# A change to a kernel

A Trainium2 kernel in Tile for eight cores. Each change is traced through the code before it is run; then its result is given, and at the end why.

## The inputs

From the reference program:

~~~python
kernel_name = 'mk_xattn_ffn_d1_seqx_r4_f427bd'
~~~

The reference program's inputs, by name, type and shape, before any split over the cores:

~~~text
x: bfloat16 [16, 128, 256]
ctx_1024: bfloat16 [16, 128, 256]
L0_xattn_wq: bfloat16 [256, 256]
L0_xattn_bq: bfloat16 [256]
L0_xattn_wk: bfloat16 [256, 256]
L0_xattn_bk: bfloat16 [256]
L0_xattn_wv: bfloat16 [256, 256]
L0_xattn_bv: bfloat16 [256]
L0_ffn_Wg: bfloat16 [256, 8]
L0_ffn_bg: bfloat16 [8]
L0_ffn_W1: bfloat16 [8, 256, 1024]
L0_ffn_b1: bfloat16 [8, 1024]
L0_ffn_W2: bfloat16 [8, 1024, 256]
L0_ffn_b2: bfloat16 [8, 256]
~~~

## The kernel

This version passes the check below.

~~~python
import contextlib
import itertools
import concourse.bass as bass
import concourse.tile as tile
from concourse import dve_ops
from concourse import mybir
from concourse.libnrt import (
    PhysicalAddress,
    get_dma_mask_from_physical,
    logical_to_physical_core_id,
)
F32 = mybir.dt.float32
BF16 = mybir.dt.bfloat16
I32 = mybir.dt.int32
U32 = mybir.dt.uint32
ALU = mybir.AluOpType
ACT = mybir.ActivationFunctionType
AX = mybir.AxisListType
ENG = mybir.EngineType
NE = 8
WIN = 256
def input_shard_spec():
    cores = ("core_a", "core_b", "hbm")
    return {"x": (cores, None, None), "ctx_1024": (cores, None, None)}
def kernel(tc, ins, outs):
    nc = tc.nc
    out = outs[0]
    x_d, ctx_d = ins["x"], ins["ctx_1024"]
    nosync = mybir.DependencyInfo(
        mybir.DependencyClass.NoSync, mybir.DependencyReason.DATA
    )
    def after(inst, dep):
        tc.add_manual_dep(inst.ins, dep.ins.name, nosync, reason="shape register")
    with contextlib.ExitStack() as st:
        cst = st.enter_context(tc.sbuf_pool(name="cst", bufs=1))
        wrk = st.enter_context(tc.sbuf_pool(name="wrk", bufs=1))
        st.enter_context(tc.manual_schedule(engines={ENG.PE, ENG.Activation, ENG.DVE}))
        def sb(shape, dt, name):
            return cst.tile(shape, dt, name=name)
        def tmp(shape, name, dt=F32):
            return wrk.tile(shape, dt, name=name)
        kpn = "(k p) n -> p k n"
        x_sb = sb([128, 2, 256], BF16, "x_sb")
        nc.sync.dma_start(x_sb[:], x_d[:, :, :].rearrange("b t d -> t b d"))
        c_sb = sb([128, 2, 256], BF16, "c_sb")
        nc.scalar.dma_start(c_sb[:], ctx_d[:, :, :].rearrange("b t d -> t b d"))
        wkn = sb([128, 2, 256], BF16, "wkn")
        nc.sync.dma_start(wkn[:], ins["L0_xattn_wk"][:, :].rearrange(kpn, p=128))
        wqn = sb([128, 2, 256], BF16, "wqn")
        nc.scalar.dma_start(wqn[:], ins["L0_xattn_wq"][:, :].rearrange(kpn, p=128))
        nc.scalar.preload_act_table(ACT.Exp)
        wv = sb([128, 2, 256], BF16, "wv")
        nc.sync.dma_start(wv[:], ins["L0_xattn_wv"][:, :].rearrange(kpn, p=128))
        bv_b = sb([128, 256], BF16, "bv_b")
        nc.sync.dma_start(bv_b[:], ins["L0_xattn_bv"][:].partition_broadcast(128))
        wg_bf = sb([128, 2, 8], BF16, "wg_bf")
        for k in range(2):
            nc.sync.dma_start(
                wg_bf[:, k, :],
                ins["L0_ffn_Wg"][:, :].rearrange("(g k q) n -> k g q n", g=4, k=2)[k],
            )
        bg_b = sb([128, 8], BF16, "bg_b")
        nc.sync.dma_start(bg_b[:], ins["L0_ffn_bg"][:].partition_broadcast(128))
        b1n = sb([128, 128], BF16, "b1n")
        nc.scalar.dma_start(
            b1n[0:64, :], ins["L0_ffn_b1"][:, :].rearrange("e (a p) -> (e a) p", p=128)
        )
        w1 = [sb([128, 2, 1024], BF16, f"w1_{e}") for e in range(NE)]
        w2 = [sb([128, 8, 256], BF16, f"w2_{e}") for e in range(NE)]
        for e in range(NE):
            nc.sync.dma_start(w1[e][:], ins["L0_ffn_W1"][e, :, :].rearrange(kpn, p=128))
        for e in range(NE):
            nc.sync.dma_start(w2[e][:], ins["L0_ffn_W2"][e, :, :].rearrange(kpn, p=128))
        ident = sb([128, 128], BF16, "ident")
        nc.gpsimd.memset(ident[:], 0.0)
        nc.gpsimd.affine_select(
            out=ident[:], in_=ident[:], compare_op=ALU.not_equal, fill=1.0, base=0,
            pattern=[[-1, 128]], channel_multiplier=1,
        )
        bqrow = sb([128, 16, 32], BF16, "bqrow")
        nc.vector.memset(bqrow[:], 0.0)
        nc.gpsimd.dma_start(
            bqrow[0:1, :, 0:16], ins["L0_xattn_bq"][:].rearrange("(o h d) -> o h d", o=1, d=16)
        )
        warm_w = sb([128, 512], BF16, "warm_w")
        nc.vector.memset(warm_w[:], 0.5)
        mhalf = sb([128, 2], F32, "mhalf")
        nc.gpsimd.memset(mhalf[:], -0.5)
        wk = sb([128, 2, 16, 32], BF16, "wk")
        wq = sb([128, 2, 16, 32], BF16, "wq")
        nc.vector.memset(wk[:], 0.0)
        nc.vector.memset(wq[:], 0.0)
        ones = sb([128, 128], BF16, "ones")
        nc.vector.memset(ones[:], 1.0)
        negm = [[sb([128, 4, 32], BF16, f"negm{b}{p}") for p in range(2)] for b in range(2)]
        for b in range(2):
            nc.vector.memset(negm[b][0][:], 0.0)
            nc.gpsimd.memset(negm[b][1][:], 0.0)
        kc = sb([1, 4], I32, "kc")
        for i, v in enumerate((1, WIN, 2, 4)):
            nc.gpsimd.memset(kc[0:1, i:i + 1], v)
        v_sb = sb([128, 2, 16, 17], BF16, "v_sb")
        nc.gpsimd.memset(v_sb[:, :, :, 16:17], 1.0)
        selm = sb([128, 4, 4], BF16, "selm")
        nc.gpsimd.memset(selm[:], 0.0)
        nc.gpsimd.affine_select(
            out=selm[:], in_=selm[:], compare_op=ALU.not_equal, fill=1.0, base=0,
            pattern=[[-32, 4], [-1, 4]], channel_multiplier=1,
        )
        x1 = sb([128, 2, 256], F32, "x1")
        cT = sb([128, 2, 256], BF16, "cT")
        xT = sb([128, 2, 256], BF16, "xT")
        kT = sb([128, 2, 4, 128], BF16, "kT")
        qT = sb([128, 2, 4, 128], BF16, "qT")
        xn = sb([128, 2, 256], BF16, "xn")
        mT = sb([128, 2, 128], BF16, "mT")
        pT = sb([128, 2, 4, 4, 128], BF16, "pT")
        x1T = sb([128, 2, 2, 128], F32, "x1T")
        x2 = sb([128, 2, 256], BF16, "x2")
        lg = sb([128, 2, 8], F32, "lg")
        mask = sb([128, 2, 8], F32, "mask")
        b1T = sb([128, 64], BF16, "b1T")
        m2 = sb([128, 2, 2, 8], BF16, "m2")
        rk = sb([128, 2, 8], F32, "rk")
        nb = sb([128, 2], F32, "nb")
        mx = sb([128, 2, 8], F32, "mx")
        mi = sb([128, 2, 8], U32, "mi")
        wgc = sb([128, 2, 8], F32, "wgc")
        hv = "p k (h d) -> p k h d"
        def bs(b):
            return slice(b * 128, (b + 1) * 128)
        def loads(ap, eng, lo, hi):
            _, vals = nc.values_load_multi_w_load_instructions(
                ap, engines=[eng], min_val=lo, max_val=hi,
                skip_runtime_bounds_check_because="token counts of 256 tokens",
            )
            return vals
        with tc.psum_pool(name="pa", bufs=1, reuse_waits="tile") as pa:
            def bank(i, dt=F32):
                n = 512 if dt == F32 else 1024
                return pa.tile([128, n], dt, name=f"bank{i}", tag=f"k{i}", bufs=1)
            def keep_busy(tile_, n, heads=16):
                for _ in range(n):
                    nc.tensor.matmul(
                        tile_[:, 0:heads * 32], lhsT=warm_w[:, 0:128], rhs=warm_w[:, 0:heads * 32],
                        start=True, stop=True,
                    )
            wb = bank(7)
            keep_busy(wb, 4)
            mva = sb([128, 2, 2], F32, "mva")
            rsa = sb([128, 2], F32, "rsa")
            s6 = [tmp([128, 6], f"as{b}") for b in range(2)]
            vea = tmp([128, 2], "vea")
            def stats(b):
                nc.vector.bn_aggr(mva[:, b, :], s6[b][:])
                nc.vector.tensor_scalar(
                    vea[:, b:b + 1], mva[:, b, 1:2], 1e-5, None, op0=ALU.add
                )
                return nc.gpsimd.tensor_tensor(
                    rsa[:, b:b + 1], vea[:, b:b + 1], mhalf[:, 0:1], op=ALU.pow
                )
            def normed(b):
                nc.vector.tensor_scalar(
                    xn[:, b, :], x_sb[:, b, :], mva[:, b, 0:1], rsa[:, b:b + 1],
                    op0=ALU.subtract, op1=ALU.mult,
                )
            nc.vector.bn_stats(s6[0][:], x_sb[:, 0, :])
            stats(0)
            nc.vector.tensor_copy(wk[:, :, :, 0:16], wkn[:].rearrange(hv, d=16))
            nc.vector.bn_stats(s6[1][:], x_sb[:, 1, :])
            normed(0)
            pow1 = stats(1)
            nc.vector.tensor_copy(wq[:, :, :, 0:16], wqn[:].rearrange(hv, d=16))
            def later(inst):
                after(inst, pow1)
            identf = sb([128, 128], F32, "identf")
            later(nc.gpsimd.tensor_copy(identf[:], ident[:]))
            xb = sb([128, 2, 256], F32, "xb")
            later(nc.gpsimd.tensor_tensor(
                xb[:], x_sb[:], bv_b[:, None, :].to_broadcast([128, 2, 256]), op=ALU.add
            ))
            utri = sb([128, 128], BF16, "utri")
            later(nc.gpsimd.memset(utri[:], 0.0))
            later(nc.gpsimd.affine_select(
                out=utri[:], in_=utri[:], compare_op=ALU.is_gt, fill=1.0, base=0,
                pattern=[[-1, 128]], channel_multiplier=1,
            ))
            iota = dict(allow_small_or_imprecise_dtypes=True)
            io8 = sb([128, 8], F32, "io8")
            later(nc.gpsimd.iota(io8[:], pattern=[[1, 8]], base=0, channel_multiplier=0, **iota))
            io1 = sb([128, 256], BF16, "io1")
            later(nc.gpsimd.iota(io1[:], pattern=[[1, 256]], base=1, channel_multiplier=0, **iota))
            pm = sb([128, 2, 8, 256], BF16, "pm")
            later(nc.gpsimd.memset(pm[:, 0, :, 128:256], 0.0))
            later(nc.gpsimd.memset(b1n[64:128, :], 0.0))
            ios = sb([128, 512], BF16, "ios")
            later(nc.gpsimd.iota(ios[:], pattern=[[1, 512]], base=-256, channel_multiplier=0, **iota))
            iot = sb([128, 2], F32, "iot")
            later(nc.gpsimd.iota(iot[:], pattern=[[128, 2]], base=1, channel_multiplier=1, **iota))
            tci = sb([128, 2, 2, 2], BF16, "tci")
            for i in range(2):
                later(nc.gpsimd.tensor_copy(tci[:, :, i, 0], iot[:]))
            cwb = sb([128, 2, 128], BF16, "cwb")
            later(nc.gpsimd.memset(cwb[:], 0.0))
            b2t = sb([128, 256], BF16, "b2t")
            later(nc.gpsimd.memset(b2t[:], 0.0))
            nc.gpsimd.dma_start(b2t[0:8, :], ins["L0_ffn_b2"][:, :])
            every = [sb([128, 2, 256], BF16, f"every{r}") for r in range(1, 8)]
            for b in range(2):
                tpc = bank(b, BF16)
                tpcv = tpc[:, 0:256].rearrange("p (k n) -> p k n", k=2)
                for k in range(2):
                    nc.tensor.transpose(tpcv[:, k, :], c_sb[:, b, k * 128:(k + 1) * 128], ident[:])
                nc.scalar.copy(cT[:, :, bs(b)], tpcv)
            def proj(w, g, k):
                return w[:, k, 4 * g:4 * g + 4, :].rearrange("p h d -> p (h d)")
            def keys(b, ps, groups):
                for g in groups:
                    for k in range(2):
                        nc.tensor.matmul(
                            ps[:, g * 128:(g + 1) * 128], lhsT=proj(wk, g, k), rhs=cT[:, k, bs(b)],
                            start=k == 0, stop=k == 1,
                        )
            def flip(b, i):
                tp = bank(i, BF16)
                for k in range(2):
                    nc.tensor.transpose(
                        tp[:, k * 128:(k + 1) * 128], xn[:, b, k * 128:(k + 1) * 128], ident[:]
                    )
                nc.vector.tensor_copy(
                    xT[:, :, bs(b)], tp[:, 0:256].rearrange("p (k n) -> p k n", k=2)
                )
            def queries(b, i):
                ps = bank(i)
                for g in range(4):
                    o = ps[:, g * 128:(g + 1) * 128]
                    nc.tensor.matmul(
                        o, lhsT=bqrow[:, 4 * g:4 * g + 4, :].rearrange("p h d -> p (h d)"),
                        rhs=ones[:], start=True, stop=False,
                    )
                    for k in range(2):
                        nc.tensor.matmul(
                            o, lhsT=proj(wq, g, k), rhs=xT[:, k, bs(b)], start=False, stop=k == 1
                        )
                nc.scalar.mul(qT[:, b, :, :], ps[:].rearrange("p (g n) -> p g n", g=4), 0.25)
            def scores(b, tags, warm=0):
                sbk = [bank(t) for t in tags]
                keep_busy(sbk[0], warm)
                for g in range(4):
                    for j in range(4):
                        r = slice(32 * j, 32 * j + 16)
                        nc.tensor.matmul(
                            sbk[j][:, g * 128:(g + 1) * 128], lhsT=qT[r, b, g, :], rhs=kT[r, b, g, :],
                            start=True, stop=True,
                        )
                return sbk
            def maxes(b, p, sbk):
                for j in (2 * p, 2 * p + 1):
                    nc.vector.tensor_reduce(
                        negm[b][p][:, j, 0:4], sbk[j][:].rearrange("p (g n) -> p g n", g=4),
                        axis=AX.X, op=ALU.max, negate=True,
                    )
            def flip_max(b, p, i, copy):
                tp = bank(i, BF16)
                nc.tensor.transpose(
                    tp[:, 0:128], negm[b][p][:].rearrange("p a c -> p (a c)"), ident[:]
                )
                r = slice(64 * p, 64 * p + 64)
                copy(mT[r, b, :], tp[r, 0:128])
            def shifted(b, p, tbk, groups):
                for g in groups:
                    for i in range(2):
                        j = 2 * p + i
                        r = slice(32 * j, 32 * j + 16)
                        rr = slice(32 * j, 32 * j + 32)
                        o = tbk[i][:, g * 128:(g + 1) * 128]
                        nc.tensor.matmul(
                            o, lhsT=selm[rr, j, g:g + 1].to_broadcast([32, 128]), rhs=mT[rr, b, :],
                            start=True, stop=False,
                        )
                        nc.tensor.matmul(
                            o, lhsT=kT[r, b, g, :], rhs=qT[r, b, g, :], start=False, stop=True
                        )
            def exp(b, p, i, tbk):
                nc.scalar.activation(
                    pT[:, b, 2 * p + i, :, :], tbk[i][:].rearrange("p (g n) -> p g n", g=4), ACT.Exp
                )
            def values(b, po, js):
                pov = po[:, 0:272].rearrange("p (h d) -> p h d", h=16)
                for j in js:
                    for g in range(4):
                        nc.tensor.matmul(
                            pov[:, 4 * g + j, :], lhsT=pT[:, b, j, g, :],
                            rhs=v_sb[:, b, 4 * g + j, :], start=True, stop=True,
                        )
                return pov.rearrange("p (g j) d -> p g j d", j=4)
            mvf = sb([128, 2, 2], F32, "mvf")
            rsf = sb([128, 2], F32, "rsf")
            at = [tmp([128, 4, 4, 16], f"at{b}") for b in range(2)]
            f6 = [tmp([128, 6 * (b + 1)], f"fs{b}") for b in range(2)]
            ve = [tmp([128, 1], f"fve{b}") for b in range(2)]
            rd = [tmp([128, 4, 4], f"rd{b}") for b in range(2)]
            def attended(b, pov, js):
                pv = pov[:, :, js, :]
                r = rd[b][:, :, js]
                yield nc.vector.reciprocal(r, pv[:, :, :, 16])
                n = js.stop - js.start
                a_ = at[b][:, :, js, :]
                yield nc.vector.tensor_tensor(
                    a_, pv[:, :, :, 0:16], r[:, :, :, None].to_broadcast([128, 4, n, 16]),
                    op=ALU.mult,
                )
                gj = "p (g j d) -> p g j d"
                yield nc.vector.tensor_tensor(
                    x1[:, b, 64 * js.start:64 * js.stop].rearrange(gj, g=4, j=n), a_,
                    xb[:, b, :].rearrange(gj, g=4, j=4)[:, :, js, :], op=ALU.add,
                )
            powf = {}
            def moments(b):
                if b == 0:
                    yield nc.vector.bn_stats(f6[b][:], x1[:, b, :])
                yield nc.vector.bn_aggr(mvf[:, b, :], f6[b][:])
                v = nc.vector.tensor_scalar(ve[b][:], mvf[:, b, 1:2], 1e-5, None, op0=ALU.add)
                powf[b] = nc.gpsimd.tensor_tensor(rsf[:, b:b + 1], ve[b][:], mhalf[:, 0:1], op=ALU.pow)
                yield v
            def gate_flip(b, k, ps):
                nc.tensor.transpose(ps, x1[:, b, 128 * k:128 * k + 128], identf[:])
            def gate_mm(b, gp_, ks):
                for k in ks:
                    nc.tensor.matmul(
                        gp_[:, 0:8], lhsT=x1T[:, b, k, :], rhs=wgc[:, k, :],
                        start=k == 0, stop=k == 1,
                    )
            def top2(b, gp_):
                yield nc.vector.scalar_tensor_tensor(
                    lg[:, b, :], in0=gp_[:, 0:8], scalar=rsf[:, b:b + 1], in1=bg_b[:],
                    op0=ALU.mult, op1=ALU.add,
                )
                yield nc.vector.max(mx[:, b, :], lg[:, b, :])
                yield nc.vector.max_index(mi[:, b, :], mx[:, b, :], lg[:, b, :])
                yield nc.vector.tensor_tensor(
                    m2[:, b, :, :], mi[:, b, 0:2][:, :, None].to_broadcast([128, 2, 8]),
                    io8[:, None, :].to_broadcast([128, 2, 8]), op=ALU.is_equal,
                )
                yield nc.vector.tensor_tensor(
                    mask[:, b, :], m2[:, b, 0, :], m2[:, b, 1, :], op=ALU.add
                )
            def pl(ap):
                return ap.rearrange("p (g k q) -> p k g q", k=2, g=4)
            def x1p(b):
                return x1[:, b, :].rearrange("p (k g q) -> p k g q", k=2, g=4)
            def norm2(b):
                nc.vector.scalar_tensor_tensor(
                    nb[:, b:b + 1], in0=mvf[:, b, 0:1], scalar=-1.0, in1=rsf[:, b:b + 1],
                    op0=ALU.mult, op1=ALU.mult,
                )
                nc.scalar.activation(
                    pl(x2[:, b, :]), x1p(b), ACT.Identity, bias=nb[:, b:b + 1],
                    scale=rsf[:, b:b + 1],
                )
            def rank(o, m, b, start, stop):
                for i in range(2):
                    nc.tensor.matmul(
                        o, lhsT=m[:], rhs=m2[:, b, i, :], start=start and i == 0,
                        stop=stop and i == 1,
                    )
            def run(*gens):
                gens = list(gens)
                while gens:
                    for g in list(gens):
                        if next(g, None) is None:
                            gens.remove(g)
            def windows(e):
                for b in range(2):
                    window(b, e)
            def window(b, e, raw=None):
                n = 128 * (b + 1)
                if raw is None:
                    nc.vector.tensor_scalar(
                        pm[:, b, e, 0:n], io1[:, 0:n], rk[:, b, e:e + 1], None, op0=ALU.is_equal
                    )
                else:
                    nc.vector.tensor_scalar(
                        pm[:, b, e, 0:n], io1[:, 0:n], raw[:, e:e + 1], mask[:, b, e:e + 1],
                        op0=ALU.is_equal, op1=ALU.mult,
                    )
            keep_busy(wb, 1)
            ps = bank(2)
            keys(0, ps, [0, 1])
            flip(0, 3)
            keys(0, ps, [2, 3])
            nc.scalar.copy(kT[:, 0, :, :], ps[:].rearrange("p (g n) -> p g n", g=4))
            normed(1)
            queries(0, 0)
            flip(1, 5)
            ps = bank(4)
            keys(1, ps, range(4))
            nc.scalar.copy(kT[:, 1, :, :], ps[:].rearrange("p (g n) -> p g n", g=4))
            vps = bank(6)
            def v_mm(b):
                for k in range(2):
                    nc.tensor.matmul(
                        vps[:, b * 256:(b + 1) * 256], lhsT=cT[:, k, bs(b)],
                        rhs=wv[:, k, :], start=k == 0, stop=k == 1,
                    )
            v_mm(0)
            s0 = scores(0, [2, 3, 5, 7])
            v_mm(1)
            nc.scalar.copy(
                v_sb[:, :, :, 0:16], vps[:].rearrange("p (b h d) -> p b h d", b=2, h=16)
            )
            queries(1, 1)
            maxes(0, 0, s0)
            maxes(0, 1, s0)
            keep_busy(bank(0), 1)
            flip_max(0, 0, 2, nc.scalar.copy)
            s1 = scores(1, [0, 4, 1, 6])
            maxes(1, 0, s1)
            maxes(1, 1, s1)
            t0a = [bank(2), bank(3)]
            shifted(0, 0, t0a, range(4))
            flip_max(0, 1, 5, nc.scalar.copy)
            wb = bank(7)
            keep_busy(wb, 1)
            exp(0, 0, 0, t0a)
            t0b = [bank(5), bank(7)]
            shifted(0, 1, t0b, range(4))
            exp(0, 0, 1, t0a)
            flip_max(1, 0, 0, nc.scalar.copy)
            wb = bank(4)
            keep_busy(wb, 2)
            po0 = bank(2)
            v0 = values(0, po0, [0])
            t1a = [bank(0), bank(4)]
            shifted(1, 0, t1a, range(4))
            for i in range(2):
                exp(0, 1, i, t0b)
            flip_max(1, 1, 1, nc.vector.tensor_copy)
            values(0, po0, [1])
            for i in range(2):
                exp(1, 0, i, t1a)
            po0b = bank(3)
            v0b = values(0, po0b, [2, 3])
            wgm = po0b[:, 504:512]
            for k in range(2):
                nc.tensor.matmul(
                    wgm, lhsT=ones[:], rhs=wg_bf[:, k, :], start=k == 0, stop=k == 1
                )
            t1b = [bank(1), bank(6)]
            shifted(1, 1, t1b, range(4))
            for i in range(2):
                exp(1, 1, i, t1b)
            nc.scalar.preload_act_table(ACT.Gelu_apprx_tanh)
            wb = bank(7)
            po1 = bank(5)
            v1 = values(1, po1, [0, 1])
            keep_busy(wb, 2)
            def centred():
                for k in range(2):
                    yield nc.vector.scalar_tensor_tensor(
                        wgc[:, k, :], in0=wgm, scalar=-1.0 / 256, in1=wg_bf[:, k, :],
                        op0=ALU.mult, op1=ALU.add,
                    )
            def stats1(k):
                return nc.vector.bn_stats(
                    f6[1][:, 6 * k:6 * k + 6], x1[:, 1, 128 * k:128 * k + 128]
                )
            run(attended(0, v0, slice(0, 2)))
            a0, a1 = attended(0, v0b, slice(2, 4)), attended(1, v1, slice(0, 2))
            for a_ in (a0, a0, a1, a0, a1, a1):
                next(a_)
            po1b = bank(0)
            v1b = values(1, po1b, [2])
            xp0 = bank(2)
            gate_flip(0, 0, xp0[:, 0:128])
            keep_busy(wb, 1)
            gate_flip(0, 1, xp0[:, 128:256])
            nc.scalar.copy(x1T[:, 0, :, :], xp0[:, 0:256].rearrange("p (k n) -> p k n", k=2))
            values(1, po1b, [3])
            mom0 = moments(0)
            att = attended(1, v1b, slice(2, 4))
            cen = centred()
            next(mom0)
            next(att)
            stats1(0)
            next(att)
            next(mom0)
            next(att)
            next(mom0)
            next(cen)
            stats1(1)
            next(cen)
            run(moments(1))
            xp1 = [bank(1), bank(6)]
            gate_flip(1, 0, xp1[0][:, 0:128])
            nc.scalar.copy(x1T[:, 1, 0, :], xp1[0][:, 0:128])
            keep_busy(wb, 4)
            gate_flip(1, 1, xp1[1][:, 0:128])
            nc.scalar.copy(x1T[:, 1, 1, :], xp1[1][:, 0:128])
            g0, g1 = bank(5), bank(2)
            gate_mm(1, g1, [0])
            gate_mm(0, g0, [0])
            gate_mm(1, g1, [1])
            gate_mm(0, g0, [1])
            keep_busy(wb, 4)
            t2, u2 = top2(0, g0), top2(1, g1)
            next(u2)
            next(t2)
            next(u2)
            next(t2)
            norm2(0)
            norm2(1)
            next(u2)
            next(t2)
            next(u2)
            next(t2)
            next(u2)
            next(t2)
            b1p = bank(0, BF16)
            nc.tensor.transpose(b1p[:, 0:128], b1n[:], ident[:])
            nc.scalar.copy(b1T[:], b1p[:, 0:64])
            one_pe = loads(kc[0:1, 0:1], ENG.PE, 1, 256)[0]
            one_x, win_x, two_x, four_x = loads(kc[0:1, :], ENG.Activation, 1, 256)
            rk0p = bank(6)
            rank(rk0p[:, 0:8], utri, 0, True, True)
            cntp = bank(3)
            rank(cntp[:, 0:8], ones, 0, True, False)
            rk1p = bank(4)
            rank(rk1p[:, 0:8], ones, 0, True, False)
            rank(cntp[:, 0:8], ones, 1, False, True)
            rank(rk1p[:, 0:8], utri, 1, False, True)
            ex = tmp([128, 2, 8], "ex")
            nc.vector.tensor_tensor(
                ex[:], lg[:], mx[:, :, 0:1].to_broadcast([128, 2, 8]), op=ALU.subtract
            )
            th = tmp([128, 2, 8], "th")
            nc.scalar.activation(th[:], ex[:], ACT.Tanh, scale=0.5)
            ci = sb([1, 16], I32, "ci")
            nc.vector.tensor_scalar(ci[0:1, 0:8], cntp[0:1, 0:8], 1.0, None, op0=ALU.max)
            window(0, 0, rk0p)
            window(1, 0, rk1p)
            nc.vector.tensor_tensor(rk[:, 0, :], rk0p[:, 0:8], mask[:, 0, :], op=ALU.mult)
            nc.vector.tensor_tensor(rk[:, 1, :], rk1p[:, 0:8], mask[:, 1, :], op=ALU.mult)
            window(0, 1)
            window(1, 1)
            cnt = sb([128, 8], F32, "cnt")
            nc.vector.tensor_copy(cnt[:], cntp[:, 0:8])
            windows(2)
        off = sb([128, 8], F32, "off")
        with tc.collective(
            replica_groups=[list(range(8))], shared_outs=[t[:] for t in every], sems=7
        ) as cc, tc.psum_pool(name="pf", bufs=1, reuse_waits="tile") as pf:
            h = [sb([128, 8, WIN], BF16, f"h{e}") for e in range(NE)]
            xe = [sb([128, 2, WIN], BF16, f"xe{e}") for e in range(NE)]
            ys = [sb([128, 512 + WIN], BF16, f"ys{i}") for i in range(2)]
            yl = [sb([128, 512 + WIN], BF16, f"yl{i}") for i in range(2)]
            last = slice(256, 512)
            yps = [pf.tile([128, 2, WIN], F32, name=f"yps{i}", tag=f"yp{i}", bufs=1) for i in range(2)]
            pe_sh = [nc.tensor.shape_register(e) for e in range(NE)]
            pe_bc = [nc.tensor.shape_register(8 + e) for e in range(NE)]
            ac_x = [nc.scalar.shape_register(e) for e in range(NE)]
            ac_h = [nc.scalar.shape_register(8 + e) for e in range(NE)]
            dv_h = [nc.vector.shape_register(e) for e in range(NE)]
            dv_b = [nc.vector.shape_register(8 + e) for e in range(NE)]
            hb = [sb([128, 8, WIN], F32, f"hb{i}") for i in range(2)]
            mv_pe, mv_x, mv_dv = [], [], {}
            cnt_pe = list(loads(ci[0:1, 0:2], ENG.PE, 1, 256))
            cnt_act = list(loads(ci[0:1, 0:2], ENG.Activation, 1, 256))
            late = range(3, NE - 1)
            def dve_shapes(e):
                m = nc.vector.move_shape(
                    [dv_h[e], dv_b[e], dv_h[e + 1], dv_b[e + 1]],
                    [
                        [(1, cnt_dve[e]), (WIN, 4)], [(0, cnt_dve[e]), (1, 4)],
                        [(1, cnt_dve[e + 1]), (WIN, 4)], [(0, cnt_dve[e + 1]), (1, 4)],
                    ],
                )
                mv_dv[e] = mv_dv[e + 1] = m
            def set_shapes(e):
                m = nc.tensor.move_shape(
                    [pe_sh[e], pe_bc[e], pe_sh[e + 1], pe_bc[e + 1]],
                    [
                        [(one_pe, cnt_pe[e])], [(0, cnt_pe[e])],
                        [(one_pe, cnt_pe[e + 1])], [(0, cnt_pe[e + 1])],
                    ],
                )
                mv_pe.extend([m, m])
                m = nc.scalar.move_shape(
                    [ac_x[e], ac_h[e], ac_x[e + 1], ac_h[e + 1]],
                    [
                        [(one_x, cnt_act[e]), (win_x, two_x)], [(one_x, cnt_act[e]), (win_x, four_x)],
                        [(one_x, cnt_act[e + 1]), (win_x, two_x)],
                        [(one_x, cnt_act[e + 1]), (win_x, four_x)],
                    ],
                )
                mv_x.extend([m, m])
            def gather(e):
                xg = pf.tile([128, 2, WIN], F32, name="xg", tag="one", bufs=2)
                for dk in range(2):
                    for b in range(2):
                        m = nc.tensor.matmul(
                            xg[:, dk, :].shape_from_register(pe_sh[e]),
                            lhsT=x2[:, b, dk * 128:(dk + 1) * 128],
                            rhs=pm[:, b, e, :].shape_from_register(pe_sh[e]),
                            start=b == 0, stop=b == 1,
                        )
                        after(m, mv_pe[e])
                a = nc.scalar.activation(
                    xe[e][:].shape_from_register(ac_x[e]), xg[:].shape_from_register(ac_x[e]), ACT.Copy
                )
                after(a, mv_x[e])
            def gelu(e, lo, src):
                a = nc.scalar.activation(
                    h[e][:, lo:lo + 4, :].shape_from_register(ac_h[e]),
                    src.shape_from_register(ac_h[e]), ACT.Gelu_apprx_tanh,
                )
                after(a, mv_x[e])
            def layer1(e):
                for hf in range(2):
                    hp = pf.tile([128, 4, WIN], F32, name="hp", tag="two", bufs=2)
                    lo = 4 * hf
                    for i in range(4):
                        fb = lo + i
                        row = e * 8 + fb
                        if e not in late:
                            m = nc.tensor.matmul(
                                hp[:, i, :].shape_from_register(pe_sh[e]), lhsT=b1n[:],
                                rhs=ident[:, row:row + 1].to_broadcast([128, WIN])
                                .shape_from_register(pe_bc[e]),
                                start=True, stop=False,
                            )
                            after(m, mv_pe[e])
                        for k in range(2):
                            m = nc.tensor.matmul(
                                hp[:, i, :].shape_from_register(pe_sh[e]),
                                lhsT=w1[e][:, k, fb * 128:(fb + 1) * 128],
                                rhs=xe[e][:, k, :].shape_from_register(pe_sh[e]),
                                start=e in late and k == 0, stop=k == 1,
                            )
                            after(m, mv_pe[e])
                    if e not in late:
                        gelu(e, lo, hp[:])
                        continue
                    r0 = 8 * e + lo
                    c = nc.vector.custom_op(
                        dve_ops.TENSOR_ADD_SAT,
                        out=hb[e % 2][:, lo:lo + 4, :].shape_from_register(dv_h[e]),
                        in0=hp[:].shape_from_register(dv_h[e]),
                        in1=b1T[:, r0:r0 + 4][:, :, None].to_broadcast([128, 4, WIN])
                        .shape_from_register(dv_b[e]),
                        s0=3.0e38, s1=-3.0e38,
                    )
                    after(c, mv_dv[e])
                    gelu(e, lo, hb[e % 2][:, lo:lo + 4, :])
            def y_of(e, db):
                return yps[db][:, e % 2, :] if e < NE - 1 else y7[db][:]
            def layer2(e):
                for db in range(2):
                    for fb in range(8):
                        m = nc.tensor.matmul(
                            y_of(e, db).shape_from_register(pe_sh[e]),
                            lhsT=w2[e][:, fb, db * 128:(db + 1) * 128],
                            rhs=h[e][:, fb, :].shape_from_register(pe_sh[e]),
                            start=fb == 0, stop=fb == 7,
                        )
                        after(m, mv_pe[e])
                if e < 2:
                    nc.scalar.copy(ys[0][:, bass.ds(off_act[e], WIN)], y_of(e, 0))
                else:
                    nc.vector.tensor_copy(
                        (ys, yl)[e == NE - 1][0][:, bass.ds(off_dve[e], WIN)], y_of(e, 0)
                    )
            def layer2_out(e):
                nc.scalar.copy((ys, yl)[e == NE - 1][1][:, bass.ds(off_act[e], WIN)], y_of(e, 1))
            V = nc.vector
            cw = sb([128, 2, 8], F32, "cw")
            ps_ = tmp([128, 2, 8], "posm")
            ph, pt = tmp([128, 2], "ph"), tmp([128, 2], "pt")
            pc = tmp([128, 2, 2], "pc")
            phl = sb([128, 2, 2, 512], BF16, "phl")
            dx = tmp([128, 2, 8], "dx")
            zs, es, rdn = tmp([128, 2], "zs"), tmp([128, 2], "es"), tmp([128, 2], "rdn")
            em, ch = tmp([128, 2, 8], "em"), tmp([128, 2, 8], "ch")
            chs, cts = tmp([128, 2], "chs"), tmp([128, 2], "cts")
            cum = tmp([128, 8], "cum")
            def wide(ap):
                return ap[:, :, None].to_broadcast([128, 2, 8])
            def one_hots(b, i):
                V.tensor_scalar(
                    phl[:, b, i, :], ios[:], pc[:, b, i:i + 1], None, op0=ALU.is_equal
                )
            xh = sb([128, 256], BF16, "xh")
            xl = sb([128, 256], BF16, "xl")
            after(nc.gpsimd.tensor_copy(pl(xh[:]), x1p(1)), powf[1])
            nc.gpsimd.tensor_tensor(pl(xl[:]), x1p(1), pl(xh[:]), op=ALU.subtract)
            set_shapes(0)
            gather(0)
            gather(1)
            for i in range(2):
                nc.tensor.matmul(
                    yps[i][:].rearrange("p a n -> p (a n)"), lhsT=ident[:],
                    rhs=warm_w[:], start=True, stop=True,
                )
            cnt_pe += loads(ci[0:1, 2:8], ENG.PE, 1, 256)
            cnt_act += loads(ci[0:1, 2:8], ENG.Activation, 1, 256)
            V.tensor_tensor_scan(cum[:], ones[:, 0:8], cnt[:], 0.0, op0=ALU.mult, op1=ALU.add)
            V.tensor_scalar(dx[:], th[:], -1.0, 1.0, op0=ALU.mult, op1=ALU.add)
            V.tensor_tensor(off[:], cum[:], cnt[:], op=ALU.subtract)
            windows(3)
            V.tensor_copy(ci[0:1, 8:16], off[0:1, :])
            V.reciprocal(dx[:], dx[:])
            V.tensor_tensor(
                ps_[:], rk[:], off[:, None, :].to_broadcast([128, 2, 8]), op=ALU.add
            )
            windows(4)
            layer1(0)
            set_shapes(2)
            gather(2)
            off_act = loads(ci[0:1, 8:16], ENG.Activation, 0, 512)
            V.scalar_tensor_tensor(
                ex[:], in0=th[:], scalar=1.0, in1=dx[:], op0=ALU.add, op1=ALU.mult
            )
            V.tensor_tensor(ps_[:], ps_[:], mask[:], op=ALU.mult)
            windows(5)
            off_dve = (None, None) + tuple(loads(ci[0:1, 10:16], ENG.DVE, 0, 512))
            cnt_dve = (None,) * 3 + tuple(loads(ci[0:1, 3:8], ENG.DVE, 1, 256))
            V.tensor_reduce(zs[:], ex[:], axis=AX.X, op=ALU.add)
            V.tensor_reduce(ph[:], ps_[:], axis=AX.X, op=ALU.max)
            V.tensor_tensor(em[:], ex[:], mask[:], op=ALU.mult)
            V.tensor_reduce(pt[:], ps_[:], axis=AX.X, op=ALU.add)
            V.tensor_scalar(pc[:, :, 0], ph[:], -257.0, None, op0=ALU.add)
            V.tensor_reduce(es[:], em[:], axis=AX.X, op=ALU.add)
            V.scalar_tensor_tensor(
                pc[:, :, 1], in0=pt[:], scalar=-257.0, in1=ph[:], op0=ALU.add, op1=ALU.subtract
            )
            windows(6)
            layer1(1)
            set_shapes(4)
            gather(3)
            layer2(0)
            layer2_out(0)
            V.scalar_tensor_tensor(
                es[:], in0=zs[:], scalar=1e-8, in1=es[:], op0=ALU.mult, op1=ALU.add
            )
            V.tensor_tensor(ch[:], ps_[:], wide(ph), op=ALU.is_equal)
            windows(7)
            V.reciprocal(rdn[:], es[:])
            one_hots(0, 0)
            V.tensor_tensor(cw[:], em[:], wide(rdn), op=ALU.mult)
            one_hots(0, 1)
            V.tensor_tensor(ch[:], ch[:], cw[:], op=ALU.mult)
            V.tensor_reduce(cts[:], cw[:], axis=AX.X, op=ALU.add)
            V.tensor_reduce(chs[:], ch[:], axis=AX.X, op=ALU.add)
            nc.gpsimd.tensor_copy(cwb[:, :, 0:8], cw[:])
            layer1(2)
            set_shapes(6)
            gather(4)
            layer2(1)
            layer2_out(1)
            one_hots(1, 0)
            V.tensor_copy(tci[:, :, 0, 1], chs[:])
            one_hots(1, 1)
            V.tensor_tensor(tci[:, :, 1, 1], cts[:], chs[:], op=ALU.subtract)
            dve_shapes(3)
            layer1(3)
            gather(5)
            tcp = pf.tile([128, 4, 2], F32, name="tcp", tag="one", bufs=2)
            for s in range(4):
                n = 0
                for b in range(2):
                    for i in range(2):
                        nc.tensor.matmul(
                            tcp[:, s, :], lhsT=phl[:, b, i, s * 128:(s + 1) * 128],
                            rhs=tci[:, b, i, :], start=n == 0, stop=n == 3,
                        )
                        n += 1
            tcs = sb([128, 4, 2], F32, "tcs")
            nc.vector.tensor_copy(tcs[:], tcp[:])
            layer2(2)
            layer2_out(2)
            cTp = pf.tile([128, 2, 128], BF16, name="cTp", tag="one", bufs=2)
            for b in range(2):
                nc.tensor.transpose(cTp[:, b, :], cwb[:, b, :], ident[:])
            cwT = sb([128, 2, 128], BF16, "cwT")
            nc.scalar.copy(cwT[:], cTp[:])
            layer1(4)
            gather(6)
            layer2(3)
            layer2_out(3)
            dve_shapes(5)
            layer1(5)
            gather(7)
            layer2(4)
            layer2_out(4)
            sm = sb([128, 4, 256], BF16, "sm")
            def weights(s):
                nc.vector.tensor_scalar(
                    sm[:, s, :], io1[:], tcs[:, s, 0:1], tcs[:, s, 1:2],
                    op0=ALU.is_equal, op1=ALU.mult,
                )
            layer1(6)
            layer2(5)
            layer2_out(5)
            weights(0)
            weights(1)
            weights(2)
            layer1(7)
            layer2(6)
            layer2_out(6)
            weights(3)
            nc.vector.tensor_copy(yl[0][:, last], ys[0][:, last])
            nc.vector.tensor_copy(yl[1][:, last], ys[1][:, last])
            y7 = [pf.tile([128, WIN], F32, name=f"y7{db}", tag="one", bufs=2) for db in range(2)]
            for db in range(2):
                nc.tensor.matmul(
                    y7[db][:], lhsT=ident[:], rhs=warm_w[:, 0:WIN], start=True, stop=True
                )
            layer2(7)
            layer2_out(7)
            o_sb = [sb([128, 256], BF16, f"o_sb{b}") for b in range(2)]
            acc = [pf.tile([128, 256], F32, name=f"acc{b}", tag=f"yp{b}", bufs=1) for b in range(2)]
            ysl = sb([128, 4, 256], BF16, "ysl")
            def put(b, lhsT, rhs, start=False, stop=False):
                nc.tensor.matmul(acc[b][:], lhsT=lhsT, rhs=rhs, start=start, stop=stop)
            def slots(t, tiles):
                for i, s in enumerate(tiles):
                    for db in range(2):
                        nc.tensor.transpose(
                            t[:, i, db, :], (ys, yl)[s > 1][db][:, s * 128:(s + 1) * 128], ident[:]
                        )
            def combine(b, tiles, stop=False):
                for s in tiles:
                    put(b, sm[:, s, b * 128:(b + 1) * 128], ysl[:, s, :], stop=stop and s == tiles[-1])
            tp = pf.tile([128, 2, 2, 128], BF16, name="tp", tag="two", bufs=2)
            slots(tp, [0, 1])
            nc.vector.tensor_copy(
                ysl[:, 0:2, :].rearrange("p s (d n) -> p s d n", d=2), tp[:]
            )
            for b in range(2):
                put(b, cwT[:, b, :], b2t[:], start=True)
            put(1, ident[:], xh[:])
            put(1, ident[:], xl[:])
            for s in (2, 3):
                tp = pf.tile(
                    [128, 2, 2, 128], BF16, name="tp", tag="two" if s == 2 else "one", bufs=2
                )
                slots(tp, [s])
                (nc.vector.tensor_copy if s == 3 else nc.scalar.copy)(
                    ysl[:, s, :].rearrange("p (d n) -> p d n", d=2), tp[:, 0, :, :]
                )
            combine(0, [0, 1])
            combine(1, [0, 1])
            combine(0, [2, 3], stop=True)
            combine(1, [2, 3], stop=True)
            ov = out[:, :, :].rearrange("(r b) t d -> b t r d", b=2)
            nc.vector.tensor_tensor(pl(o_sb[0][:]), pl(acc[0][:]), x1p(0), op=ALU.add)
            nc.scalar.copy(o_sb[1][:], acc[1][:])
            for arm in tc.SwitchCoreId([ENG.Pool, ENG.SP, ENG.Activation]):
                rank = arm.logical % 8
                root = logical_to_physical_core_id(
                    arm.logical - rank, arm.node_id_4, trn_type="TRN2"
                )
                me = arm.pa.phys
                if rank == 0:
                    cc.wait_entry_barrier(synchronizes=[t[:] for t in every])
                    for b in range(2):
                        nc.sync.dma_start(ov[b, :, 0, :], o_sb[b][:])
                    for r in range(1, 8):
                        p = logical_to_physical_core_id(
                            arm.logical + r, arm.node_id_4, trn_type="TRN2"
                        )
                        inc = bin(get_dma_mask_from_physical(p, root)).count("1")
                        t = every[r - 1]
                        cc.wait_inc(cc.sems[r - 1], 2 * inc, acquire=[t[:]])
                        q = (nc.gpsimd, nc.sync, nc.scalar)[r % 3]
                        q.dma_start(ov[:, :, r, :].rearrange("b t d -> t b d"), t[:])
                else:
                    pa_ = PhysicalAddress.from_phys(root, node_id=arm.node_id_4)
                    for b in range(2):
                        cc.remote_dma(
                            every[rank - 1][:, b, :], o_sb[b][:], remote_sem=cc.sems[rank - 1],
                            pid=pa_.pnc, routing_id=pa_.rid,
                            dma_engine_mask=get_dma_mask_from_physical(me, root),
                        )
~~~

## The check

Each version is built for the chip and then run in the instruction-level simulator with its race detector on. The run must end, and the outputs must be finite and agree with the reference within bounds. A version can fail by a data race, a semaphore race, a deadlock, NaN or inf, wrong values, a read of memory that it has not written, or a refusal by the build. The simulator fills memory that was never written with NaN and refuses most reads of bytes that still belong to an earlier tile. Tile gives a tile its slot at its first write; tiles of one tag take their slots in the order in which the code first writes them, while other ready work may be reordered; a deadlock over slots is found when the kernel is built. The race detector takes semaphore waits and drains, with what follows from them, as order. Queue order serves between TensorE's matmuls and transposes, except in the row-tile case below; on another engine it does not order a compute instruction's write after an earlier compute instruction's read, whatever the distance. It also counts as data races, when nothing orders them, two engines on one PSUM bank and 32-partition quadrant, reads included; two matmuls from different row tiles of one tiling mode into one bank and quadrant; and two Pool instructions in which different Q7 cores both read or both write the same 16 partitions, the cores being counted from each operand's start partition. A wait on an engine's compute instruction covers its earlier compute instructions. Most reads of SBUF or PSUM bytes last written under another tensor's name are refused, padding included.

## Change 1, to the kernel above

~~~diff
--- before.py
+++ after.py
@@ -120,6 +120,7 @@
         lg = sb([128, 2, 8], F32, "lg")
         mask = sb([128, 2, 8], F32, "mask")
         b1T = sb([128, 64], BF16, "b1T")
+        b2T = sb([128, 16], F32, "b2T")
         m2 = sb([128, 2, 2, 8], BF16, "m2")
         rk = sb([128, 2, 8], F32, "rk")
         nb = sb([128, 2], F32, "nb")
@@ -200,11 +201,9 @@
             tci = sb([128, 2, 2, 2], BF16, "tci")
             for i in range(2):
                 later(nc.gpsimd.tensor_copy(tci[:, :, i, 0], iot[:]))
-            cwb = sb([128, 2, 128], BF16, "cwb")
-            later(nc.gpsimd.memset(cwb[:], 0.0))
-            b2t = sb([128, 256], BF16, "b2t")
-            later(nc.gpsimd.memset(b2t[:], 0.0))
-            nc.gpsimd.dma_start(b2t[0:8, :], ins["L0_ffn_b2"][:, :])
+            nc.gpsimd.dma_start(
+                b1n[64:80, :], ins["L0_ffn_b2"][:, :].rearrange("e (a p) -> (e a) p", p=128)
+            )
             every = [sb([128, 2, 256], BF16, f"every{r}") for r in range(1, 8)]
             for b in range(2):
                 tpc = bank(b, BF16)
@@ -516,9 +515,10 @@
             next(t2)
             next(u2)
             next(t2)
-            b1p = bank(0, BF16)
+            b1p = bank(5, BF16)
             nc.tensor.transpose(b1p[:, 0:128], b1n[:], ident[:])
             nc.scalar.copy(b1T[:], b1p[:, 0:64])
+            nc.scalar.copy(b2T[:], b1p[:, 64:80])
             one_pe = loads(kc[0:1, 0:1], ENG.PE, 1, 256)[0]
             one_x, win_x, two_x, four_x = loads(kc[0:1, :], ENG.Activation, 1, 256)
             rk0p = bank(6)
@@ -556,6 +556,11 @@
             yl = [sb([128, 512 + WIN], BF16, f"yl{i}") for i in range(2)]
             last = slice(256, 512)
             yps = [pf.tile([128, 2, WIN], F32, name=f"yps{i}", tag=f"yp{i}", bufs=1) for i in range(2)]
+            for i in range(2):
+                nc.tensor.matmul(
+                    yps[i][:].rearrange("p a n -> p (a n)"), lhsT=ident[:],
+                    rhs=warm_w[:], start=True, stop=True,
+                )
             pe_sh = [nc.tensor.shape_register(e) for e in range(NE)]
             pe_bc = [nc.tensor.shape_register(8 + e) for e in range(NE)]
             ac_x = [nc.scalar.shape_register(e) for e in range(NE)]
@@ -664,14 +669,22 @@
                             start=fb == 0, stop=fb == 7,
                         )
                         after(m, mv_pe[e])
+                o = (ys, yl)[e == NE - 1][0]
                 if e < 2:
-                    nc.scalar.copy(ys[0][:, bass.ds(off_act[e], WIN)], y_of(e, 0))
+                    nc.scalar.activation(
+                        o[:, bass.ds(off_act[e], WIN)], y_of(e, 0), ACT.Identity,
+                        bias=b2T[:, 2 * e:2 * e + 1],
+                    )
                 else:
-                    nc.vector.tensor_copy(
-                        (ys, yl)[e == NE - 1][0][:, bass.ds(off_dve[e], WIN)], y_of(e, 0)
+                    nc.vector.tensor_scalar(
+                        o[:, bass.ds(off_dve[e], WIN)], y_of(e, 0), b2T[:, 2 * e:2 * e + 1], None,
+                        op0=ALU.add,
                     )
             def layer2_out(e):
-                nc.scalar.copy((ys, yl)[e == NE - 1][1][:, bass.ds(off_act[e], WIN)], y_of(e, 1))
+                nc.scalar.activation(
+                    (ys, yl)[e == NE - 1][1][:, bass.ds(off_act[e], WIN)], y_of(e, 1), ACT.Identity,
+                    bias=b2T[:, 2 * e + 1:2 * e + 2],
+                )
             V = nc.vector
             cw = sb([128, 2, 8], F32, "cw")
             ps_ = tmp([128, 2, 8], "posm")
@@ -689,18 +702,9 @@
                 V.tensor_scalar(
                     phl[:, b, i, :], ios[:], pc[:, b, i:i + 1], None, op0=ALU.is_equal
                 )
-            xh = sb([128, 256], BF16, "xh")
-            xl = sb([128, 256], BF16, "xl")
-            after(nc.gpsimd.tensor_copy(pl(xh[:]), x1p(1)), powf[1])
-            nc.gpsimd.tensor_tensor(pl(xl[:]), x1p(1), pl(xh[:]), op=ALU.subtract)
             set_shapes(0)
             gather(0)
             gather(1)
-            for i in range(2):
-                nc.tensor.matmul(
-                    yps[i][:].rearrange("p a n -> p (a n)"), lhsT=ident[:],
-                    rhs=warm_w[:], start=True, stop=True,
-                )
             cnt_pe += loads(ci[0:1, 2:8], ENG.PE, 1, 256)
             cnt_act += loads(ci[0:1, 2:8], ENG.Activation, 1, 256)
             V.tensor_tensor_scan(cum[:], ones[:, 0:8], cnt[:], 0.0, op0=ALU.mult, op1=ALU.add)
@@ -751,7 +755,6 @@
             V.tensor_tensor(ch[:], ch[:], cw[:], op=ALU.mult)
             V.tensor_reduce(cts[:], cw[:], axis=AX.X, op=ALU.add)
             V.tensor_reduce(chs[:], ch[:], axis=AX.X, op=ALU.add)
-            nc.gpsimd.tensor_copy(cwb[:, :, 0:8], cw[:])
             layer1(2)
             set_shapes(6)
             gather(4)
@@ -778,11 +781,6 @@
             nc.vector.tensor_copy(tcs[:], tcp[:])
             layer2(2)
             layer2_out(2)
-            cTp = pf.tile([128, 2, 128], BF16, name="cTp", tag="one", bufs=2)
-            for b in range(2):
-                nc.tensor.transpose(cTp[:, b, :], cwb[:, b, :], ident[:])
-            cwT = sb([128, 2, 128], BF16, "cwT")
-            nc.scalar.copy(cwT[:], cTp[:])
             layer1(4)
             gather(6)
             layer2(3)
@@ -804,17 +802,15 @@
             weights(0)
             weights(1)
             weights(2)
+            y7 = [pf.tile([128, WIN], F32, name=f"y7{db}", tag="one", bufs=2) for db in range(2)]
+            for db in range(2):
+                nc.vector.memset(y7[db][:], 0.0)
             layer1(7)
             layer2(6)
             layer2_out(6)
             weights(3)
             nc.vector.tensor_copy(yl[0][:, last], ys[0][:, last])
             nc.vector.tensor_copy(yl[1][:, last], ys[1][:, last])
-            y7 = [pf.tile([128, WIN], F32, name=f"y7{db}", tag="one", bufs=2) for db in range(2)]
-            for db in range(2):
-                nc.tensor.matmul(
-                    y7[db][:], lhsT=ident[:], rhs=warm_w[:, 0:WIN], start=True, stop=True
-                )
             layer2(7)
             layer2_out(7)
             o_sb = [sb([128, 256], BF16, f"o_sb{b}") for b in range(2)]
@@ -828,18 +824,16 @@
                         nc.tensor.transpose(
                             t[:, i, db, :], (ys, yl)[s > 1][db][:, s * 128:(s + 1) * 128], ident[:]
                         )
-            def combine(b, tiles, stop=False):
+            def combine(b, tiles):
                 for s in tiles:
-                    put(b, sm[:, s, b * 128:(b + 1) * 128], ysl[:, s, :], stop=stop and s == tiles[-1])
+                    put(
+                        b, sm[:, s, b * 128:(b + 1) * 128], ysl[:, s, :], start=s == 0, stop=s == 3
+                    )
             tp = pf.tile([128, 2, 2, 128], BF16, name="tp", tag="two", bufs=2)
             slots(tp, [0, 1])
             nc.vector.tensor_copy(
                 ysl[:, 0:2, :].rearrange("p s (d n) -> p s d n", d=2), tp[:]
             )
-            for b in range(2):
-                put(b, cwT[:, b, :], b2t[:], start=True)
-            put(1, ident[:], xh[:])
-            put(1, ident[:], xl[:])
             for s in (2, 3):
                 tp = pf.tile(
                     [128, 2, 2, 128], BF16, name="tp", tag="two" if s == 2 else "one", bufs=2
@@ -850,11 +844,11 @@
                 )
             combine(0, [0, 1])
             combine(1, [0, 1])
-            combine(0, [2, 3], stop=True)
-            combine(1, [2, 3], stop=True)
+            combine(0, [2, 3])
+            combine(1, [2, 3])
             ov = out[:, :, :].rearrange("(r b) t d -> b t r d", b=2)
-            nc.vector.tensor_tensor(pl(o_sb[0][:]), pl(acc[0][:]), x1p(0), op=ALU.add)
-            nc.scalar.copy(o_sb[1][:], acc[1][:])
+            for b in range(2):
+                nc.vector.tensor_tensor(pl(o_sb[b][:]), pl(acc[b][:]), x1p(b), op=ALU.add)
             for arm in tc.SwitchCoreId([ENG.Pool, ENG.SP, ENG.Activation]):
                 rank = arm.logical % 8
                 root = logical_to_physical_core_id(
~~~

### Trace

1. The hunks, in order.
 - New SBUF tile `b2T` [128, 16] F32.
 - `cwb`, `b2t`, their memsets and the b2 load go. A Pool DMA now loads b2 into `b1n[64:80, :]`.
 - `b1p` moves from tag k0 to k5, and a second ACT copy writes `b2T` from columns 64:80.
 - The fill of `yps` moves to the top of the `pf` block.
 - `layer2` and `layer2_out` evacuate with a bias add instead of a copy.
 - `xh`, `xl`, the old place of the `yps` fill, the `cwb` copy, `cTp` and `cwT` go.
 - `y7` is created before `layer1(7)` and zeroed by DVE instead of filled by PE.
 - `combine` opens `acc` at s == 0 and closes it at s == 3; the four opening `put` lines go.
 - `o_sb[1]` becomes a DVE add of `acc[1]` and `x1p(1)`.

2. Does the b2 load put the right rows into `b1n`? "e (a p) -> (e a) p" of [8, 256] gives 16 rows, with row 2e+a holding b2[e, 128a:128a+128]. They land on partitions 64 to 79. Three writers touch `b1n`: the ACT DMA on 0:64, the Pool memset on 64:128 and the new DMA on 64:80. The last two overlap, and the DMA is written later in the code, so Tile records the write-after-write on the same tensor. That the DMA lacks `later(...)` does not matter: the edge comes from the bytes. Rows 80 to 127 remain zero, so all 128 rows are written before any read.

3. Can those rows disturb layer 1? `lhsT=b1n[:]` meets `rhs=ident[:, row:row + 1]` with row = 8e+fb. For e = 0 row runs 0 to 7, for e = 2 it runs 16 to 23, and for e = 7 it runs 56 to 63. The column is 1 at that partition and 0 at 64 to 79. A finite b2 times 0 adds 0.

4. Is tag k5 free for `b1p`? Its last tile is `g0 = bank(5)`, written by `gate_mm(0, ...)` and read only by the first yield of `top2(0, g0)`. All six `next(t2)` and `next(u2)` pairs stand before `b1p`, so the PE transpose waits for one DVE read that comes earlier in DVE's order. That read needs `rsf` and `g0`, both produced earlier. There is no cycle. No later `bank(5)` exists in `pa`. Both readers of `b1p` are ACT copies, so the bank sees one writer and one reading engine, with data dependencies between them.

5. Are the columns of `b2T` right? The transpose sends row 64+2e+a to column 64+2e+a, and the copy moves 64:80 to 0:16. `b2T[p, 2e+a]` is thus b2[e, 128a+p]. In `layer2` the output partitions of `y_of(e, db)` are features 128·db+p. The columns used are 2e for db 0 and 2e+1 for db 1: e = 0 gives 0 and 1, e = 3 gives 6 and 7, e = 7 gives 14 and 15. They agree.

6. Are the new evacuations legal? ACT computes func(scale·in + bias) with a [128, 1] pointer bias, here fp32. DVE `tensor_scalar` has one PSUM tensor and an fp32 pointer in SBUF, both starting at partition 0, with SBUF output. The Trainium skill's ScalarE page places copy and identity among the cheap functions that fill every table set, so the Gelu set does not make Identity miss; `norm2` also runs Identity. The engines and `bass.ds` offsets per expert are the same as in the copies replaced, and Tile's edges on `ys` and `yl` follow from the same ranges.

7. Is b2 counted once per slot with the right weight? Expert e writes 256 columns from off[e], and expert e+1 overwrites from off[e+1] = off[e]+cnt[e]. Slot off[e]+r keeps y plus b2[e]. `sm` carries that slot's combine weight for the token, so the sum over a token's two slots gives cw·(y + b2), equal to the former sum of cw·y and `cwT`·`b2t`. For an expert with count 0, `ci` is 1 and its column falls to the next expert's write, or to column 512 and beyond for expert 7. Rounding occurs in bf16 after the add, a similar size to before.

8. Does the moved `yps` fill cover every read? Each fill writes 512 fp32 columns, both halves of the tile. `y_of(e, db)` for e = 0 to 6 is read over all 256 columns while matmuls write only the counted ones; the rest hold 0.5 or an older finite y. The fill stands before `layer2(0)`. Its inputs `ident` and `warm_w` are long written. Coming first in `pf`, it may wait for the last reader of some `pa` bank, whichever bank `pf` maps there, but all those readers precede it in the code and need nothing of `pf`. The exact map is not printed, and the conclusion does not depend on it.

9. Could the early `y7` deadlock on tag "one" with two slots? First writes run xg0 to xg5, tcp, xg6, xg7, y70, y71, and last the s == 3 `tp`. Removing `cTp` shifts slots but not order. The two DVE memsets need the readers of xg6 and xg7, which are the ACT copies to `xe[6]` and `xe[7]`. Those come in `gather(6)` and `gather(7)`, ahead of `layer1(6)`, and depend on PE gathers and `pm` windows, never on a DVE instruction after the memset. DVE then goes on to the `layer2(6)` evacuation. The final `tp` waits for a y7 read by DVE or ACT in expert 7's evacuations, which precede it.

10. Is a DVE memset a sound substitute for the PE fill? The dtype is fp32, legal for a DVE write to PSUM. PE's `layer2(7)` must wait for it on an overlapping range of the same tile, which is a cross-engine edge Tile emits. ACT's read of the old xg orders the old PE write before the memset. The skill's PSUM page warns that VectorE writes leave the written-bits unchanged; here `start=fb == 0` clears and overwrites, so no stale bit enters the sum. Columns beyond the count read 0 plus b2, finite. y70 and y71 take two slots sized by xg at 2 KiB, hence separate banks, and no other engine is in them during the memset.

11. Does `acc` start properly? For b = 0 the order is s = 0 start, s = 1, then s = 2 and s = 3 stop; b = 1 is the same in its own bank. Between these come only writes to the other `acc`, so neither start clears an open group. `acc[b]` reuses yp{b} after experts 5 and 6 are evacuated, before this point. `sm` for all four s is made by `weights(0..3)` and `ysl` by the copies after `slots`.

12. Does the residual for b = 1 match? `attended(1, ...)` stores halves as (k g q), so `x1p(1)` gives k, g, q, and `pl` reads `acc[1]` as (g k q) into the same order. Only one input is PSUM. The x1 residual formerly came through `xh + xl`, so it is counted once. No surviving line names `cwb`, `b2t`, `xh`, `xl` or `cwT`. SBUF shrinks: 64 bytes of `b2T` replace several 512-byte tiles.

13. Weighing: every suspicion closed. The riskiest new access is the DVE zeroing of `y7` in recycled "one" slots ahead of `layer1(7)`. It is closed by the ACT reads in `gather(6)` and `gather(7)` before it and `start=fb == 0` after it. The remaining doubt lies in the unprinted bank map of `pf`. The forecast is a pass.

Verdict before the run: it passes the check (chance of passing: 86 in 100).

### Result

The version passed the check.

## Why change 1 passed

A near version read memory that it had not written, or went out of bounds:

~~~text
concourse.bass_interp.WorkerFailure: Worker process crashed during simulation: 1 (exit code 1), 2 (exit code 1), 3 (exit code 1), 4 (exit code 1), 5 (exit code 1), 6 (exit code 1), 7 (exit code 1), 8 (exit code 1)
Worker 1 raised RuntimeError: Attempt to read data for psum tensor yps0_673 (id: 48) accessed memory that's potentially conflicting with
- bank7_517 (line 142, id: 36)
(The other workers' errors are in this exception's `raised`, and on stderr.)
~~~

From that version to this one:

~~~diff
--- before.py
+++ after.py
@@ -516,5 +516,5 @@
             next(u2)
             next(t2)
-            b1p = bank(0, BF16)
+            b1p = bank(5, BF16)
             nc.tensor.transpose(b1p[:, 0:128], b1n[:], ident[:])
             nc.scalar.copy(b1T[:], b1p[:, 0:64])
@@ -557,4 +557,9 @@
             last = slice(256, 512)
             yps = [pf.tile([128, 2, WIN], F32, name=f"yps{i}", tag=f"yp{i}", bufs=1) for i in range(2)]
+            for i in range(2):
+                nc.tensor.matmul(
+                    yps[i][:].rearrange("p a n -> p (a n)"), lhsT=ident[:],
+                    rhs=warm_w[:], start=True, stop=True,
+                )
             pe_sh = [nc.tensor.shape_register(e) for e in range(NE)]
             pe_bc = [nc.tensor.shape_register(8 + e) for e in range(NE)]
@@ -798,4 +803,7 @@
             weights(1)
             weights(2)
+            y7 = [pf.tile([128, WIN], F32, name=f"y7{db}", tag="one", bufs=2) for db in range(2)]
+            for db in range(2):
+                nc.vector.memset(y7[db][:], 0.0)
             layer1(7)
             layer2(6)
@@ -804,5 +812,4 @@
             nc.vector.tensor_copy(yl[0][:, last], ys[0][:, last])
             nc.vector.tensor_copy(yl[1][:, last], ys[1][:, last])
-            y7 = [pf.tile([128, WIN], F32, name=f"y7{db}", tag="one", bufs=2) for db in range(2)]
             layer2(7)
             layer2_out(7)
~~~

The weakest place is the set of columns that an expert does not fill. `layer2` writes `y_of(e, db).shape_from_register(pe_sh[e])`, so only the counted columns, but the evacuation reads all 256 of `y_of(e, 0)`.

In the starting kernel a matmul of `warm_w` filled both `yps` tiles after `gather(1)`. The change removes that fill and writes it directly after the `yps` tiles are created: `lhsT=ident[:], rhs=warm_w[:], start=True, stop=True` over "p a n -> p (a n)", all 512 columns. Every later read then meets bytes written under the name `yps`.

The near version had neither fill. Its message names `yps0_673` as conflicting with `bank7_517`: the PSUM bytes behind `yps0` were last written under `bank7`. That is the checker's rule that most reads of bytes last written under another tensor's name are refused. The likely reader is the first evacuation of `y_of(0, 0)`; the message does not name the instruction.

`y7` has the same pattern: `layer2(7)` fills only counted columns. The change zeroes it with `nc.vector.memset(y7[db][:], 0.0)`, while the near version had no fill. Whether it would have been refused there is not run, since the run stopped on `yps0`. The zeroing leaves the written bits alone (PSUM page), and `start=fb == 0` overwrites.

On a chip. No chip run of this version is shown, and a pass in the simulator leaves that open.

The trace in hindsight. Step 8 decided it: the fill covers both halves of `yps` before `layer2(0)`, exactly what the near version lacked. Step 10 gave the matching cover for `y7`.

Step 4 is false in its count: "All six `next(t2)` and `next(u2)` pairs". `top2` yields five times, and the code has five of each. Its conclusion stands, because the first yield alone reads `g0`.

The doubt in step 13 about the unprinted bank map did not matter to the pass; the message shows that in the near version `yps0` lay over bytes of `bank7`. No finding rested on a guess.

To carry over. When a PSUM fill is moved or replaced in a kernel whose matmuls write a run-time number of columns, check that each tile read at full width is still filled, under its own name, before its first read.
